# Two-layer compressed interaction network over gathered embeddings with an MLP head

A Trainium2 kernel in raw Bass, and a series of changes to it. Each change is traced through the code, then its result is given.

The kernel handles 512 samples in 16 chunks of 32. The gpsimd queue gathers embedding rows, the scalar and vector engines split them into high and low parts, and DMAs through a DRAM buffer place them in `x_parts` and `x_wide`. Layer 0 builds pair sums by matmul, squares them on the scalar engine and contracts them into `acc0`; layer 1 runs five steps per chunk, in which the vector engine forms products in a three-slot ring `z` and the tensor engine contracts them into `acc1`, four of the five steps from a high and a low part. Reduced features go to `feat_a` and `feat_b`, and a three-layer MLP runs on an early and a late range of columns. Each engine has its own instruction queue, and counted semaphores order all work between queues.

## The inputs

The reference program's inputs, by name, type and shape:

~~~text
dense_ctx: float32 [512, 16]
ids: int32 [512, 39]
tbl_0: float32 [12500, 16]
tbl_1: float32 [12500, 16]
tbl_2: float32 [1000, 16]
tbl_3: float32 [12500, 16]
tbl_4: float32 [1000, 16]
tbl_5: float32 [125000, 16]
tbl_6: float32 [12500, 16]
tbl_7: float32 [1250, 16]
tbl_8: float32 [1250, 16]
tbl_9: float32 [12500, 16]
tbl_10: float32 [1250, 16]
tbl_11: float32 [125000, 16]
tbl_12: float32 [12500, 16]
tbl_13: float32 [1000, 16]
tbl_14: float32 [1250, 16]
tbl_15: float32 [1250, 16]
tbl_16: float32 [1250, 16]
tbl_17: float32 [12500, 16]
tbl_18: float32 [12500, 16]
tbl_19: float32 [125000, 16]
tbl_20: float32 [125000, 16]
tbl_21: float32 [1000, 16]
tbl_22: float32 [12500, 16]
tbl_23: float32 [12500, 16]
tbl_24: float32 [1000, 16]
tbl_25: float32 [1000, 16]
tbl_26: float32 [1250, 16]
tbl_27: float32 [125000, 16]
tbl_28: float32 [1250, 16]
tbl_29: float32 [1000, 16]
tbl_30: float32 [1250, 16]
tbl_31: float32 [1250, 16]
tbl_32: float32 [1250, 16]
tbl_33: float32 [1250, 16]
tbl_34: float32 [1000, 16]
tbl_35: float32 [125000, 16]
tbl_36: float32 [1000, 16]
tbl_37: float32 [1000, 16]
tbl_38: float32 [125000, 16]
W_top1: float32 [208, 512]
b_top1: float32 [512]
W_top2: float32 [512, 256]
b_top2: float32 [256]
W_top3: float32 [256, 1]
L0_rec_W0: float32 [1521, 128]
L0_rec_W1: float32 [2496, 128]
~~~

## The kernel

This version passes the check below.

~~~python
from contextlib import ExitStack
import numpy as np
import concourse.bass as bass
from concourse import mybir
ALU = mybir.AluOpType
ACT = mybir.ActivationFunctionType
AX = mybir.AxisListType
F32 = mybir.dt.float32
F32R = mybir.dt.float32r
I32 = mybir.dt.int32
U32 = mybir.dt.uint32
P = 128
B = 512
F = 39
D = 16
HALF = 64
CB = 32
N = CB * D
CHUNKS = B // CB
DENSE = 16
M1, M2 = 512, 256
STEP = 8
FR = F + 1
QUADS = 4
SLOTS = FR * CB // P
GW = SLOTS * D
T0 = 7
DUOS = [[0, 1], [2, 3], [4, 5], [6]]
ND = len(DUOS)
G = 5
T1 = G * QUADS
SPREAD = [0]
WIDE = [1, 2, 3, 4]
SPREAD_FROM = [0, 14, 16, 37]
WIDE_FROM = [[2, 6], [30, 33], [10, 18], [22, 26]]
WHOLE = 2
VT = (G - 1) * QUADS
VG = G - 1
RING = 3
RING0 = 2
BUFS = 3
def is_v(n):
    return n % G != WHOLE
def v_count(n):
    return n // G * VG + n % G + (n % G < WHOLE)
def slot1(g):
    return QUADS * (VG if g == WHOLE else g - (g > WHOLE))
def rows_of(f):
    return [2 * QUADS * (f - STEP * q) + 2 * q for q in range(QUADS) if 0 <= f - STEP * q < 2 * STEP]
def pairs():
    order = [(f, f) for f in range(F)] + [(i, j) for i in range(F) for j in range(i + 1, F)]
    return [order[P * t:P * t + P] for t in range(T0)]
def build(nc, ids, table, select, w0a, w0b, mix, w1, wt1, bt1, wt2, bt2, wt3, dense, out):
    with ExitStack() as ctx:
        def sb(name, shape, dt=F32):
            return ctx.enter_context(nc.sbuf_tensor(name, shape, dt))
        def ps(name, shape):
            return ctx.enter_context(nc.psum_tensor(name, shape, F32))
        def sem(name):
            return ctx.enter_context(nc.semaphore(name))
        ids_sb = sb("ids_sb", [P, 1 + CHUNKS, SLOTS], I32)
        rows_sb = sb("rows_sb", [P, CHUNKS, SLOTS], U32)
        found = sb("found", [P, BUFS, 3, GW])
        x_rows = nc.dram_tensor("x_rows", (BUFS, 3, FR, N), F32, kind="Internal")
        x_wide = sb("x_wide", [P, len(WIDE), QUADS * N])
        x_parts = sb("x_parts", [P, BUFS, N], F32R)
        select_sb = sb("select_sb", [P, T0 + len(SPREAD), P], F32R)
        w0 = sb("w0", [P, T0, P])
        mix_sb = sb("mix_sb", [P, T0, F])
        w1_sb = sb("w1_sb", [P, T1, P])
        w1_hi = sb("w1_hi", [P, VT, P], F32R)
        w1_lo = sb("w1_lo", [P, VT, P], F32R)
        squares = sb("squares", [P, RING0, 2, N])
        z = sb("z", [P, RING, QUADS, N])
        z_hi = sb("z_hi", [P, RING, QUADS, N], F32R)
        z_lo = sb("z_lo", [P, RING, QUADS, N], F32R)
        staging = z[:, :, :, :].rearrange("p r a n -> p (r a n)")
        select_in = staging[:, 0:(T0 + len(SPREAD)) * P]
        w0b_sb = staging[:, (T0 + len(SPREAD)) * P:(2 * T0 + len(SPREAD)) * P]
        h = sb("h", [P, 2, N])
        direct = sb("direct", [HALF, N])
        cur1 = sb("cur1", [P, N])
        feat_a = sb("feat_a", [P, B])
        feat_b = sb("feat_b", [HALF + DENSE, B])
        wt1a_sb = sb("wt1a_sb", [P, M1])
        wt1b_sb = sb("wt1b_sb", [HALF + DENSE, M1])
        wt2_sb = sb("wt2_sb", [P, M1 // P, M2])
        wt3_sb = sb("wt3_sb", [P, M2 // P])
        bt1_sb = sb("bt1_sb", [P, M1 // P])
        bt2_sb = sb("bt2_sb", [P, M2 // P])
        y_sb = sb("y_sb", [1, B])
        spread = ps("spread", [P, QUADS, N])
        sums = ps("sums", [P, 2, N])
        acc0 = ps("acc0", [P, N])
        acc1 = ps("acc1", [P, N])
        hid1_sb = sb("hid1_sb", [P, M1 // P, B])
        hid1 = [hid1_sb[:, m, :] for m in range(M1 // P)]
        hid2 = [z[:, 2, m, :] for m in range(M2 // P)]
        hid1_acc = [sums[:, 0, :], sums[:, 1, :], acc0[:, :], spread[:, 0, :]]
        hid2_acc = [spread[:, 1 + m, :] for m in range(M2 // P)]
        y_acc = spread[0:1, 3, :]
        early, late = slice(0, B - 2 * CB), slice(B - 2 * CB, B)
        ids_in = sem("ids_in")
        select_in_done = sem("select_in_done")
        w0_in = sem("w0_in")
        mix_in = sem("mix_in")
        w1_in = sem("w1_in")
        mlp_in = sem("mlp_in")
        rows_ready = sem("rows_ready")
        select_ready = sem("select_ready")
        w0_ready = sem("w0_ready")
        mixed = sem("mixed")
        w1_hi_ready = sem("w1_hi_ready")
        w1_lo_ready = sem("w1_lo_ready")
        gathered = [sem(f"gathered_{b}") for b in range(BUFS)]
        found_hi_done = sem("found_hi_done")
        found_lo_done = sem("found_lo_done")
        rows_out = [sem(f"rows_out_{b}") for b in range(BUFS)]
        placed = [sem(f"placed_{b}") for b in range(BUFS)]
        wide_in = [sem(f"wide_in_{i}") for i in range(len(WIDE))]
        summed = sem("summed")
        squared = sem("squared")
        contracted0 = sem("contracted0")
        h_ready = sem("h_ready")
        evicted0 = sem("evicted0")
        reduced0 = sem("reduced0")
        spread_done = sem("spread_done")
        multiplied = sem("multiplied")
        half_multiplied = sem("half_multiplied")
        hi_done = sem("hi_done")
        half_hi_done = sem("half_hi_done")
        lo_done = sem("lo_done")
        contracted1_hi = sem("contracted1_hi")
        contracted1 = sem("contracted1")
        evicted1 = sem("evicted1")
        reduced1 = sem("reduced1")
        hid1_done = sem("hid1_done")
        hid1_relu = sem("hid1_relu")
        hid2_done = sem("hid2_done")
        hid2_relu = sem("hid2_relu")
        y_done = sem("y_done")
        y_ready = sem("y_ready")
        out_done = sem("out_done")
        def uses(c):
            return c // BUFS + 1
        def place(queue, c, half):
            b = c % BUFS
            queue.wait_ge(rows_out[b], 16 * uses(c))
            start = x_rows[b, half, 0, 0:1]
            queue.dma_start(x_parts[half:P:2, b, :].bitcast(F32),
                            bass.AP(start.tensor, start.offset, [[N, 2 * STEP], [STEP * N, QUADS], [1, N]])
                            ).then_inc(placed[b], 16)
        block = ctx.enter_context(nc.Block())
        @block.sync
        def _(sp):
            def lay_out(c):
                b = c % BUFS
                sp.wait_ge(found_lo_done, c + 1)
                start = x_rows[b, 0, 0, 0:1]
                sp.dma_start(bass.AP(start.tensor, start.offset, [[GW, P], [FR * N, 3], [1, GW]]),
                             found[:, b, :, :]).then_inc(rows_out[b], 16)
            def widen(c, i):
                if c:
                    sp.wait_ge(multiplied, G * (c - 1) + WIDE[i] + 1)
                def spread_row(parts, t, f, count):
                    sp.dma_start(x_wide[parts, i, t * N:(t + count) * N],
                                 x_rows[c % BUFS, 2, f:f + count, :].rearrange("f n -> (f n)").unsqueeze(0)
                                 .to_broadcast([parts.stop - parts.start, count * N])).then_inc(wide_in[i], 16)
                middle, outer = WIDE_FROM[i]
                spread_row(slice(32, 96), 0, middle, QUADS)
                if WIDE[i] == WHOLE:
                    spread_row(slice(0, 32), 0, middle, 1)
                    spread_row(slice(0, 32), 1, outer + 1, QUADS - 1)
                else:
                    spread_row(slice(0, 32), 0, outer, QUADS)
                spread_row(slice(96, P), 0, outer, QUADS)
            def bring(c):
                if c >= BUFS:
                    sp.wait_ge(placed[c % BUFS], 32 * uses(c - BUFS))
                    sp.wait_ge(multiplied, G * (c - BUFS + 1))
                lay_out(c)
                if c >= BUFS:
                    sp.wait_ge(spread_done, len(SPREAD) * (c - BUFS + 1))
                    sp.wait_ge(summed, ND * (c - BUFS + 1))
                place(sp, c, 0)
                if c:
                    place(sp, c, 1)
            sp.dma_start(ids_sb[:, :, :], ids).then_inc(ids_in, 16)
            sp.dma_start(w0[:, :, :], w0a).then_inc(w0_in, 16)
            sp.dma_start(w0b_sb, w0b).then_inc(w0_in, 16)
            sp.dma_start(w1_sb[:, :, :], w1).then_inc(w1_in, 16)
            bring(0)
            widen(0, 0)
            widen(0, 1)
            bring(1)
            widen(0, 2)
            widen(0, 3)
            widen(1, 0)
            widen(1, 1)
            bring(2)
            widen(1, 2)
            widen(1, 3)
            for dst, src in ((wt1a_sb[:, :], wt1[HALF:HALF + P, :]),
                             (wt1b_sb[0:HALF, :], wt1[0:HALF, :]),
                             (wt1b_sb[HALF:, :], wt1[HALF + P:, :]),
                             (wt2_sb[:, :, :], wt2), (wt3_sb[:, :], wt3), (bt1_sb[:, :], bt1),
                             (bt2_sb[:, :], bt2), (feat_b[HALF:, :], dense)):
                sp.dma_start(dst, src).then_inc(mlp_in, 16)
            for c in range(1, CHUNKS - 1):
                if c + 2 < CHUNKS:
                    bring(c + 2)
                for i in range(len(WIDE)):
                    widen(c + 1, i)
            sp.wait_ge(y_ready, 1)
            sp.dma_start(out, y_sb[:, :]).then_inc(out_done, 16)
            sp.wait_ge(out_done, 16)
        @block.gpsimd
        def _(pool):
            for c in range(CHUNKS):
                b = c % BUFS
                if c < 2:
                    pool.wait_ge(rows_ready, c + 1)
                if c >= BUFS:
                    pool.wait_ge(rows_out[b], 16 * uses(c - BUFS))
                for s in range(SLOTS):
                    pool.indirect_dma_start(
                        out=found[:, b, 2, s * D:s * D + D], out_offset=None, in_=table,
                        in_offset=bass.IndirectOffsetOnAxis(ap=rows_sb[:, c, s:s + 1], axis=0)
                    ).then_inc(gathered[b], 16)
        @block.scalar
        def _(act):
            def split(c):
                b = c % BUFS
                act.wait_ge(gathered[b], 16 * SLOTS * uses(c))
                nc.scalar.activation(found[:, b, 0, :].bitcast(F32R), found[:, b, 2, :],
                                     ACT.Copy).then_inc(found_hi_done, 1)
            def square(q):
                n = len(DUOS[q % ND])
                rows = slice(0, P) if n == 2 else slice(HALF, P)
                act.wait_ge(summed, q + 1)
                if q >= RING0:
                    act.wait_ge(contracted0, q - RING0 + 1)
                nc.scalar.activation(squares[rows, q % RING0, 0:n, :], sums[rows, 0:n, :], ACT.Square).then_inc(squared, 1)
            def evict0(c):
                par = c % 2
                act.wait_ge(contracted0, ND * (c + 1))
                if c >= 2:
                    act.wait_ge(multiplied, G * (c - 1))
                nc.scalar.activation(h[0:HALF, par, :], acc0[0:HALF, :], ACT.Relu, scale=0.5).then_inc(h_ready, 1)
                nc.scalar.activation(h[HALF:P, par, :], acc0[0:HALF, :], ACT.Relu, scale=0.5).then_inc(h_ready, 1)
                if c:
                    act.wait_ge(reduced0, c)
                nc.scalar.activation(direct[:, :], acc0[HALF:P, :], ACT.Relu, scale=0.5).then_inc(evicted0, 1)
            def evict1(c):
                act.wait_ge(contracted1, G * (c + 1))
                if c:
                    act.wait_ge(reduced1, c)
                nc.scalar.activation(cur1[:, :], acc1[:, :], ACT.Relu).then_inc(evicted1, 1)
            def high_part(n):
                act.wait_ge(multiplied, n + 1)
                if n >= RING and is_v(n - RING):
                    act.wait_ge(lo_done, v_count(n - RING))
                    act.wait_ge(contracted1_hi, v_count(n - RING))
                nc.scalar.activation(z_hi[:, n % RING], z[:, n % RING], ACT.Copy).then_inc(hi_done, 1)
            def hid1_act(m, batch):
                if m == 0 and batch == early:
                    act.wait_ge(mlp_in, 16 * 8)
                act.wait_ge(hid1_done, m + 1 + (M1 // P if batch == late else 0))
                nc.scalar.activation(hid1[m][:, batch], hid1_acc[m][:, batch], ACT.Relu,
                                     bias=bt1_sb[:, m:m + 1]).then_inc(hid1_relu, 1)
            def hid2_act(m, batch):
                if m == 0 and batch == early:
                    act.wait_ge(contracted1, G * CHUNKS - 2)
                act.wait_ge(hid2_done, m + 1 + (M2 // P if batch == late else 0))
                nc.scalar.activation(hid2[m][:, batch], hid2_acc[m][:, batch], ACT.Relu,
                                     bias=bt2_sb[:, m:m + 1]).then_inc(hid2_relu, 1)
            act.wait_ge(ids_in, 16)
            act.dma_start(select_in, select).then_inc(select_in_done, 16)
            act.dma_start(mix_sb[:, :, :], mix).then_inc(mix_in, 16)
            act.wait_ge(select_in_done, 16)
            nc.scalar.activation(select_sb[:, :, :].rearrange("p t m -> p (t m)"), select_in,
                                 ACT.Copy).then_inc(select_ready, 1)
            act.wait_ge(w1_in, 16)
            nc.scalar.activation(w1_hi[:, :, :], w1_sb[:, 0:VT, :], ACT.Copy).then_inc(w1_hi_ready, 1)
            split(0)
            place(act, 0, 1)
            for d in range(ND):
                square(d)
            split(1)
            evict0(0)
            act.wait_ge(half_multiplied, 1)
            nc.scalar.activation(z_hi[:, 0, 0:2], z[:, 0, 0:2], ACT.Copy).then_inc(half_hi_done, 1)
            act.wait_ge(multiplied, 1)
            nc.scalar.activation(z_hi[:, 0, 2:], z[:, 0, 2:], ACT.Copy).then_inc(hi_done, 1)
            for c in range(CHUNKS):
                for g in range(G):
                    n = G * c + g
                    if g == 0 and c < 2:
                        square(ND * (c + 1))
                    if g == 0 and c:
                        evict1(c - 1)
                    if n == 0:
                        high_part(1)
                    if g == 0 and c < 2:
                        square(ND * (c + 1) + 1)
                    if g < 2 and c + 1 < CHUNKS:
                        square(ND * (c + 1) + 2 + g)
                    if g > 2 and 0 < c < CHUNKS - 2:
                        square(ND * (c + 2) + g - 3)
                    if 0 < n < G * CHUNKS - 1 and is_v(n + 1):
                        high_part(n + 1)
                    if g == 2 and c + 1 < CHUNKS:
                        evict0(c + 1)
                    if g == 1 and c + 2 < CHUNKS:
                        split(c + 2)
                    if c == CHUNKS - 1 and g < M1 // P:
                        hid1_act(g, early)
            for m in range(M2 // P):
                hid2_act(m, early)
            evict1(CHUNKS - 1)
            for m in range(M1 // P):
                hid1_act(m, late)
            for m in range(M2 // P):
                hid2_act(m, late)
            act.wait_ge(y_done, 2)
            nc.scalar.activation(y_sb[:, :], y_acc, ACT.Copy).then_inc(y_ready, 1)
        @block.vector
        def _(dve):
            def split(c):
                b = c % BUFS
                dve.wait_ge(found_hi_done, c + 1)
                nc.vector.tensor_tensor(found[:, b, 1, :].bitcast(F32R), found[:, b, 2, :], found[:, b, 0, :],
                                        ALU.subtract).then_inc(found_lo_done, 1)
            def multiply(n):
                c, g = n // G, n % G
                if g == 0:
                    dve.wait_ge(h_ready, 2 * (c + 1))
                if g in SPREAD:
                    dve.wait_ge(spread_done, len(SPREAD) * c + SPREAD.index(g) + 1)
                    x = spread[:, :, :]
                else:
                    dve.wait_ge(wide_in[WIDE.index(g)], 16 * (4 if g == WHOLE else 3) * (c + 1))
                    x = x_wide[:, WIDE.index(g), :].rearrange("p (t n) -> p t n", n=N)
                if n >= RING and is_v(n - RING):
                    dve.wait_ge(lo_done, v_count(n - RING))
                elif n >= RING:
                    dve.wait_ge(contracted1, n - RING + 1)
                nc.vector.tensor_tensor(z[:, n % RING], x,
                                        h[:, c % 2, :].unsqueeze(1).to_broadcast([P, QUADS, N]),
                                        ALU.mult).then_inc(multiplied, 1)
            def low_part(n):
                dve.wait_ge(hi_done, v_count(n))
                if n >= RING and is_v(n - RING):
                    dve.wait_ge(contracted1, n - RING + 1)
                nc.vector.tensor_tensor(z_lo[:, n % RING], z[:, n % RING], z_hi[:, n % RING],
                                        ALU.subtract).then_inc(lo_done, 1)
            def reduce0(c):
                dve.wait_ge(evicted0, c + 1)
                nc.vector.tensor_reduce(feat_b[0:HALF, c * CB:c * CB + CB],
                                        direct[:, :].rearrange("p (b d) -> p b d", d=D), AX.X,
                                        ALU.add).then_inc(reduced0, 1)
            def reduce1(c):
                dve.wait_ge(evicted1, c + 1)
                nc.vector.tensor_reduce(feat_a[:, c * CB:c * CB + CB],
                                        cur1[:, :].rearrange("p (b d) -> p b d", d=D), AX.X,
                                        ALU.add).then_inc(reduced1, 1)
            dve.wait_ge(ids_in, 16)
            nc.vector.tensor_tensor(rows_sb[:, 0, :], ids_sb[:, 1, :], ids_sb[:, 0, :], ALU.add).then_inc(rows_ready, 1)
            nc.vector.tensor_tensor(rows_sb[:, 1:, :], ids_sb[:, 2:, :],
                                    ids_sb[:, 0:1, :].to_broadcast([P, CHUNKS - 1, SLOTS]),
                                    ALU.add).then_inc(rows_ready, 1)
            dve.wait_ge(w0_in, 32)
            nc.vector.tensor_tensor(w0[:, :, :], w0[:, :, :], w0b_sb.rearrange("p (t m) -> p t m", m=P),
                                    ALU.add).then_inc(w0_ready, 1)
            dve.wait_ge(mixed, 1)
            nc.vector.tensor_copy(w0[0:F, 0, :], acc1[0:F, 0:P]).then_inc(w0_ready, 1)
            split(0)
            dve.wait_ge(w1_hi_ready, 1)
            nc.vector.tensor_tensor(w1_lo[:, :, :], w1_sb[:, 0:VT, :], w1_hi[:, :, :],
                                    ALU.subtract).then_inc(w1_lo_ready, 1)
            dve.wait_ge(select_ready, 1)
            split(1)
            dve.wait_ge(h_ready, 2)
            dve.wait_ge(spread_done, 1)
            nc.vector.tensor_tensor(z[:, 0, 0:2], spread[:, 0:2, :],
                                    h[:, 0, :].unsqueeze(1).to_broadcast([P, 2, N]), ALU.mult).then_inc(half_multiplied, 1)
            nc.vector.tensor_tensor(z[:, 0, 2:], spread[:, 2:, :],
                                    h[:, 0, :].unsqueeze(1).to_broadcast([P, 2, N]), ALU.mult).then_inc(multiplied, 1)
            for c in range(CHUNKS):
                for g in range(G):
                    n = G * c + g
                    if g == G - 1 and 0 < c < CHUNKS - 1:
                        reduce0(c + 1)
                        reduce1(c - 1)
                    if n + 1 < G * CHUNKS:
                        multiply(n + 1)
                    if is_v(n):
                        low_part(n)
                    if n == 2:
                        reduce0(0)
                        split(2)
                    if n == G + 1:
                        reduce0(1)
                    if g == 1 and 0 < c < CHUNKS - 2:
                        split(c + 2)
                    if g == 1 and c == CHUNKS - 1:
                        reduce1(c - 1)
            reduce1(CHUNKS - 1)
        @block.tensor
        def _(pe):
            def add_up(q):
                c = q // ND
                if q % ND == 0:
                    pe.wait_ge(placed[c % BUFS], 32 * uses(c))
                if q:
                    pe.wait_ge(squared, q)
                for a, t in enumerate(DUOS[q % ND]):
                    last = nc.tensor.matmul(sums[:, a, :], select_sb[:, t, :], x_parts[:, c % BUFS, :],
                                            start=True, stop=True)
                last.then_inc(summed, 1)
            def keep_busy(acc, count):
                for _ in range(count):
                    nc.tensor.matmul(acc[:, :], select_sb[:, 0, :],
                                     select_sb[:, 0:N // P, :].rearrange("p t m -> p (t m)"), start=True, stop=True)
            def contract0(q):
                c, d = q // ND, q % ND
                if d == 0 and c:
                    pe.wait_ge(evicted0, c)
                pe.wait_ge(squared, q + 1)
                rows = slice(0, P) if d < ND - 1 else slice(HALF, P)
                for a, t in enumerate(DUOS[d]):
                    last = nc.tensor.matmul(acc0[:, :], w0[rows, t, :], squares[rows, q % RING0, a, :],
                                            start=(t == 0), stop=(t == T0 - 1))
                last.then_inc(contracted0, 1)
            def spread_out(n):
                c, i = n // G, SPREAD.index(n % G)
                if i:
                    pe.wait_ge(multiplied, G * c + SPREAD[i - 1] + 1)
                elif c:
                    pe.wait_ge(multiplied, G * (c - 1) + SPREAD[-1] + 1)
                for q in range(QUADS):
                    rows = slice(32 * q, 32 * q + 32)
                    last = nc.tensor.matmul(spread[:, q, :], select_sb[rows, T0 + i, :], x_parts[rows, c % BUFS, :],
                                            start=True, stop=True)
                last.then_inc(spread_done, 1)
            def contract1_hi(n):
                c, g, r = n // G, n % G, n % RING
                if g == 0 and c:
                    pe.wait_ge(evicted1, c)
                pe.wait_ge(*((hi_done, v_count(n)) if n else (half_hi_done, 1)))
                for a in range(QUADS):
                    t = slot1(g) + a
                    if n == 0 and a == 2:
                        pe.wait_ge(hi_done, 1)
                    nc.tensor.matmul(acc1[:, :], w1_hi[:, t, :], z_hi[:, r, a, :], start=(t == 0), stop=False)
                    last = nc.tensor.matmul(acc1[:, :], w1_lo[:, t, :], z_hi[:, r, a, :], start=False, stop=False)
                last.then_inc(contracted1_hi, 1)
            def contract1_lo(n):
                g, r = n % G, n % RING
                pe.wait_ge(lo_done, v_count(n))
                for a in range(QUADS):
                    last = nc.tensor.matmul(acc1[:, :], w1_hi[:, slot1(g) + a, :], z_lo[:, r, a, :],
                                            start=False, stop=(g == G - 1 and a == QUADS - 1))
                last.then_inc(contracted1, 1)
            def contract1_whole(n, beside):
                r = n % RING
                pe.wait_ge(multiplied, n + 1)
                nc.tensor.matmul(acc1[:, :], w1_sb[0:HALF, VT, :], z[0:HALF, r, 0, :], start=False, stop=False)
                if beside is not None:
                    contract0(beside)
                for a in range(1, QUADS):
                    last = nc.tensor.matmul(acc1[:, :], w1_sb[:, VT + a, :], z[:, r, a, :],
                                            start=False, stop=False)
                last.then_inc(contracted1, 1)
            def hid1_of(m, batch):
                cols = slice(m * P, m * P + P)
                if m == 0 and batch == early:
                    pe.wait_ge(mlp_in, 16 * 8)
                    pe.wait_ge(reduced0, CHUNKS - 2)
                    pe.wait_ge(reduced1, CHUNKS - 2)
                    pe.wait_ge(squared, ND * CHUNKS)
                if m == 2 and batch == early:
                    pe.wait_ge(evicted0, CHUNKS)
                if m == 3 and batch == early:
                    pe.wait_ge(multiplied, G * (CHUNKS - 1) + SPREAD[-1] + 1)
                if batch == late:
                    pe.wait_ge(hid1_relu, m + 1)
                nc.tensor.matmul(hid1_acc[m][:, batch], wt1b_sb[:, cols], feat_b[:, batch],
                                 start=True, stop=False)
                nc.tensor.matmul(hid1_acc[m][:, batch], wt1a_sb[:, cols], feat_a[:, batch],
                                 start=False, stop=True).then_inc(hid1_done, 1)
            def hid2_of(m, batch):
                if batch == late:
                    pe.wait_ge(hid2_relu, m + 1)
                for k in range(M1 // P):
                    if m == 0:
                        pe.wait_ge(hid1_relu, k + 1 + (M1 // P if batch == late else 0))
                    last = nc.tensor.matmul(hid2_acc[m][:, batch], wt2_sb[:, k, m * P:m * P + P], hid1[k][:, batch],
                                            start=(k == 0), stop=(k == M1 // P - 1))
                last.then_inc(hid2_done, 1)
            def y_of(batch):
                for k in range(M2 // P):
                    pe.wait_ge(hid2_relu, k + 1 + (M2 // P if batch == late else 0))
                    last = nc.tensor.matmul(y_acc[:, batch], wt3_sb[:, k:k + 1], hid2[k][:, batch],
                                            start=(k == 0), stop=(k == M2 // P - 1))
                last.then_inc(y_done, 1)
            pe.wait_ge(select_ready, 1)
            pe.wait_ge(w0_ready, 1)
            pe.wait_ge(mix_in, 16)
            for t in range(T0):
                last = nc.tensor.matmul(acc1[0:F, 0:P], mix_sb[:, t, :], w0[:, t, :],
                                        start=(t == 0), stop=(t == T0 - 1))
            last.then_inc(mixed, 1)
            pe.wait_ge(found_hi_done, 1)
            keep_busy(acc0, 21)
            add_up(0)
            spread_out(0)
            pe.wait_ge(w0_ready, 2)
            for d in range(ND):
                if d + 1 < ND:
                    add_up(d + 1)
                contract0(d)
            keep_busy(acc1, 14)
            pe.wait_ge(w1_in, 16)
            pe.wait_ge(w1_lo_ready, 1)
            add_up(ND)
            contract1_hi(0)
            add_up(ND + 1)
            contract0(ND)
            contract1_lo(0)
            contract1_hi(1)
            add_up(ND + 2)
            contract0(ND + 1)
            contract1_lo(1)
            add_up(ND + 3)
            contract0(ND + 2)
            contract1_whole(2, ND + 3)
            spread_out(G)
            contract1_hi(3)
            contract1_lo(3)
            contract1_hi(4)
            for c in range(1, CHUNKS):
                for g in range(G):
                    n = G * c + g
                    if n == G:
                        add_up(2 * ND)
                    if g == 0:
                        contract1_lo(n - 1)
                    if n == G:
                        add_up(2 * ND + 1)
                        contract0(2 * ND)
                    if (n + 2) % G in SPREAD and n + 2 < G * CHUNKS:
                        spread_out(n + 2)
                    if g < 2 and c + 1 < CHUNKS:
                        add_up(ND * (c + 1) + 2 + g)
                        contract0(ND * (c + 1) + 1 + g)
                    if g > 2 and c + 2 < CHUNKS:
                        add_up(ND * (c + 2) + g - 3)
                    if g == G - 1 and c + 2 < CHUNKS:
                        contract0(ND * (c + 2))
                    if n >= G * (CHUNKS - 1) - 1:
                        m = n - G * (CHUNKS - 1) + 1
                        if m < M1 // P:
                            hid1_of(m, early)
                        else:
                            hid2_of(m - M1 // P, early)
                    if g and is_v(n - 1):
                        contract1_lo(n - 1)
                    if n and is_v(n):
                        contract1_hi(n)
                    elif n:
                        contract1_whole(n, ND * (c + 1) + ND - 1 if c + 1 < CHUNKS else None)
            contract1_lo(G * CHUNKS - 1)
            y_of(early)
            pe.wait_ge(reduced0, CHUNKS)
            pe.wait_ge(reduced1, CHUNKS)
            for m in range(M1 // P):
                hid1_of(m, late)
            for m in range(M2 // P):
                hid2_of(m, late)
            y_of(late)
def layout(inputs):
    ids = np.ascontiguousarray(inputs["ids"]).astype(np.int32)
    tables = [np.ascontiguousarray(inputs[f"tbl_{f}"]) for f in range(F)]
    fields = list(range(F)) + [F - 1]
    starts = np.cumsum([0] + [t.shape[0] for t in tables])[fields].astype(np.int32)
    by_slot = np.zeros((P, 1 + CHUNKS, SLOTS), np.int32)
    by_slot[:, 0] = np.repeat(starts, CB).reshape(P, SLOTS)
    for c in range(CHUNKS):
        by_slot[:, 1 + c] = ids[c * CB:c * CB + CB, fields].T.reshape(P, SLOTS)
    from_w0 = np.asarray(inputs["L0_rec_W0"]).reshape(F, F, P)
    w0a, w0b = np.zeros((2, T0 * P, P), np.float32)
    select = np.zeros((P, T0 + len(SPREAD), P), np.float32)
    mix = np.zeros((T0 * P, F), np.float32)
    for t, tile_pairs in enumerate(pairs()):
        for r, (i, j) in enumerate(tile_pairs, HALF if t == T0 - 1 else 0):
            w0a[t * P + r] = from_w0[i, j]
            if i != j:
                w0b[t * P + r] = from_w0[j, i]
            for f in (i, j):
                row = rows_of(f)[0]
                select[row:row + 2, t, r] = 1.0
                mix[t * P + r, f] = -1.0 if i != j else 2.0
    w1 = np.zeros((P, T1, P), np.float32)
    from_w1 = np.asarray(inputs["L0_rec_W1"]).reshape(F, HALF, P)
    for i, g in enumerate(SPREAD):
        for q in range(QUADS):
            for a in range(2):
                f = SPREAD_FROM[q] + 2 * i + a
                row = [r for r in rows_of(f) if r // 32 == q][0]
                select[row:row + 2, T0 + i, HALF * a:HALF * a + HALF] = 1.0
                w1[HALF * a:HALF * a + HALF, slot1(g) + q] = from_w1[f]
    for i, g in enumerate(WIDE):
        middle, outer = WIDE_FROM[i]
        for k in range(QUADS):
            first = g == WHOLE and k == 0
            for p in range(HALF if first else P):
                f = (middle if first or 32 <= p < 96 else outer) + k
                w1[p, slot1(g) + k] = from_w1[f, p % HALF]
    def by_tile(a):
        return np.ascontiguousarray(a.reshape(T0, P, -1).transpose(1, 0, 2))
    return {
        "ids": by_slot,
        "table": np.concatenate(tables),
        "select": select.reshape(P, (T0 + len(SPREAD)) * P),
        "w0a": by_tile(w0a),
        "w0b": by_tile(w0b).reshape(P, T0 * P),
        "mix": by_tile(mix),
        "w1": w1,
        "wt1": np.asarray(inputs["W_top1"]),
        "bt1": np.ascontiguousarray(np.asarray(inputs["b_top1"]).reshape(M1 // P, P).T),
        "wt2": np.ascontiguousarray(np.asarray(inputs["W_top2"]).reshape(M1 // P, P, M2).transpose(1, 0, 2)),
        "bt2": np.ascontiguousarray(np.asarray(inputs["b_top2"]).reshape(M2 // P, P).T),
        "wt3": np.ascontiguousarray(np.asarray(inputs["W_top3"]).reshape(M2 // P, P).T),
        "dense": np.ascontiguousarray(np.asarray(inputs["dense_ctx"]).T),
    }
def kernel(**inputs):
    import concourse.bacc as bacc
    from concourse.bass_utils import run_bass_kernel_spmd
    nc = bacc.Bacc("TRN2", target_bir_lowering=False, num_devices=1)
    arrays, args = {}, []
    for name, a in layout(inputs).items():
        arrays[f"in_{name}_dram"] = a
        args.append(nc.dram_tensor(f"in_{name}_dram", a.shape, mybir.dt.from_np(a.dtype), kind="ExternalInput").ap())
    args.append(nc.dram_tensor("out_0_dram", (1, B), F32, kind="ExternalOutput").ap())
    build(nc, *args)
    got = run_bass_kernel_spmd(nc, [arrays], core_ids=[0]).results[0]["out_0_dram"]
    return got.reshape(B, 1)
~~~

## The check

Each version is built for the chip and then run in the instruction-level simulator with its race detector on. The run must end, and the outputs must be finite and agree with the reference within bounds. A version can fail by a data race (a PSUM bank conflict among them), a semaphore race, a deadlock, NaN or inf, wrong values, a read of memory that it has not written, or a refusal by the build. The simulator fills memory that was never written with NaN and refuses most reads of bytes that still belong to an earlier tile.

## Change 1, to the kernel above

~~~diff
--- before.py
+++ after.py
@@ -482,7 +482,7 @@
                 if m == 2 and batch == early:
                     pe.wait_ge(evicted0, CHUNKS)
                 if m == 3 and batch == early:
-                    pe.wait_ge(multiplied, G * (CHUNKS - 1) + SPREAD[-1] + 1)
+                    pe.wait_ge(multiplied, G * CHUNKS)
                 if batch == late:
                     pe.wait_ge(hid1_relu, m + 1)
                 nc.tensor.matmul(hid1_acc[m][:, batch], wt1b_sb[:, cols], feat_b[:, batch],
@@ -504,7 +504,6 @@
                     last = nc.tensor.matmul(y_acc[:, batch], wt3_sb[:, k:k + 1], hid2[k][:, batch],
                                             start=(k == 0), stop=(k == M2 // P - 1))
                 last.then_inc(y_done, 1)
-            pe.wait_ge(select_ready, 1)
             pe.wait_ge(w0_ready, 1)
             pe.wait_ge(mix_in, 16)
             for t in range(T0):
~~~

The change raises the `multiplied` count that `hid1_of(3, early)` waits for to `G * CHUNKS` and removes the tensor queue's opening wait on `select_ready`. Two things are to be checked: whether `multiplied` can reach `G * CHUNKS` without any tensor instruction queued behind that wait, and whether the remaining wait on `found_hi_done` orders the write of `select_sb` before its first matmul read.

In the tensor loop `hid1_of(m, early)` has m = n - 74, so m = 3 falls at n = 77. `G * CHUNKS` is 80, the count that `multiply(79)` completes. That multiply waits for `lo_done` 62 from `low_part(76)`, which needs `contracted1` 74 from `contract1_lo(73)` at n = 74, and `hi_done` 62 from `high_part(76)`, queued on scalar ahead of `hid1_act(0, early)`. The vector queue also passes `reduce1(14)`; through `evict1(14)` it needs `contracted1` 75, from `contract1_lo(74)` at n = 75. Every tensor instruction in the chain precedes the wait, so the count reaches 80.

`select_sb` is written by the scalar activation that increments `select_ready`. The opening tensor matmuls read only `mix_sb` and `w0`. The first read of `select_sb` is in `keep_busy(acc0, 21)`, behind `pe.wait_ge(found_hi_done, 1)`. The scalar `split(0)` makes that increment later on the same queue. The Trainium skill's page "PSUM — Partial Sum Buffer" calls ScalarE's queue strict FIFO and says that engine-attached updates fire on completion, so the write comes first.

Verdict: it passes the check.

Result: the version passed the check.

## Change 2, to the kernel above

This one passes the check and is taken as given; a later change starts from it.

~~~diff
--- before.py
+++ after.py
@@ -186,9 +186,13 @@
                 if c:
                     place(sp, c, 1)
             sp.dma_start(ids_sb[:, :, :], ids).then_inc(ids_in, 16)
-            sp.dma_start(w0[:, :, :], w0a).then_inc(w0_in, 16)
-            sp.dma_start(w0b_sb, w0b).then_inc(w0_in, 16)
             sp.dma_start(w1_sb[:, :, :], w1).then_inc(w1_in, 16)
+            for dst, src in ((wt1a_sb[:, :], wt1[HALF:HALF + P, :]),
+                             (wt1b_sb[0:HALF, :], wt1[0:HALF, :]),
+                             (wt1b_sb[HALF:, :], wt1[HALF + P:, :]),
+                             (wt2_sb[:, :, :], wt2), (wt3_sb[:, :], wt3), (bt1_sb[:, :], bt1),
+                             (bt2_sb[:, :], bt2), (feat_b[HALF:, :], dense)):
+                sp.dma_start(dst, src).then_inc(mlp_in, 16)
             bring(0)
             widen(0, 0)
             widen(0, 1)
@@ -200,12 +204,6 @@
             bring(2)
             widen(1, 2)
             widen(1, 3)
-            for dst, src in ((wt1a_sb[:, :], wt1[HALF:HALF + P, :]),
-                             (wt1b_sb[0:HALF, :], wt1[0:HALF, :]),
-                             (wt1b_sb[HALF:, :], wt1[HALF + P:, :]),
-                             (wt2_sb[:, :, :], wt2), (wt3_sb[:, :], wt3), (bt1_sb[:, :], bt1),
-                             (bt2_sb[:, :], bt2), (feat_b[HALF:, :], dense)):
-                sp.dma_start(dst, src).then_inc(mlp_in, 16)
             for c in range(1, CHUNKS - 1):
                 if c + 2 < CHUNKS:
                     bring(c + 2)
@@ -276,6 +274,8 @@
                                      bias=bt2_sb[:, m:m + 1]).then_inc(hid2_relu, 1)
             act.wait_ge(ids_in, 16)
             act.dma_start(select_in, select).then_inc(select_in_done, 16)
+            act.dma_start(w0[:, :, :], w0a).then_inc(w0_in, 16)
+            act.dma_start(w0b_sb, w0b).then_inc(w0_in, 16)
             act.dma_start(mix_sb[:, :, :], mix).then_inc(mix_in, 16)
             act.wait_ge(select_in_done, 16)
             nc.scalar.activation(select_sb[:, :, :].rearrange("p t m -> p (t m)"), select_in,
@@ -389,22 +389,20 @@
             for c in range(CHUNKS):
                 for g in range(G):
                     n = G * c + g
-                    if g == G - 1 and 0 < c < CHUNKS - 1:
-                        reduce0(c + 1)
-                        reduce1(c - 1)
                     if n + 1 < G * CHUNKS:
                         multiply(n + 1)
+                    if n == 2:
+                        split(2)
                     if is_v(n):
                         low_part(n)
-                    if n == 2:
+                    if n == 0:
                         reduce0(0)
-                        split(2)
-                    if n == G + 1:
-                        reduce0(1)
                     if g == 1 and 0 < c < CHUNKS - 2:
                         split(c + 2)
-                    if g == 1 and c == CHUNKS - 1:
+                    if g == 1 and c:
                         reduce1(c - 1)
+                    if g == G - 1 and c + 1 < CHUNKS:
+                        reduce0(c + 1)
             reduce1(CHUNKS - 1)
         @block.tensor
         def _(pe):
@@ -504,15 +502,14 @@
                     last = nc.tensor.matmul(y_acc[:, batch], wt3_sb[:, k:k + 1], hid2[k][:, batch],
                                             start=(k == 0), stop=(k == M2 // P - 1))
                 last.then_inc(y_done, 1)
-            pe.wait_ge(select_ready, 1)
             pe.wait_ge(w0_ready, 1)
             pe.wait_ge(mix_in, 16)
             for t in range(T0):
                 last = nc.tensor.matmul(acc1[0:F, 0:P], mix_sb[:, t, :], w0[:, t, :],
                                         start=(t == 0), stop=(t == T0 - 1))
             last.then_inc(mixed, 1)
-            pe.wait_ge(found_hi_done, 1)
-            keep_busy(acc0, 21)
+            pe.wait_ge(select_ready, 1)
+            keep_busy(acc0, 36)
             add_up(0)
             spread_out(0)
             pe.wait_ge(w0_ready, 2)
~~~

## Change 3, on top of change 2

This one passes the check and is taken as given; a later change starts from it.

~~~diff
--- before.py
+++ after.py
@@ -93,13 +93,12 @@
         sums = ps("sums", [P, 2, N])
         acc0 = ps("acc0", [P, N])
         acc1 = ps("acc1", [P, N])
-        hid1_sb = sb("hid1_sb", [P, M1 // P, B])
-        hid1 = [hid1_sb[:, m, :] for m in range(M1 // P)]
-        hid2 = [z[:, 2, m, :] for m in range(M2 // P)]
+        hid1 = [z[:, 2, m, :] for m in range(M1 // P)]
+        hid2 = [z[:, 0, m, :] for m in range(M2 // P)]
         hid1_acc = [sums[:, 0, :], sums[:, 1, :], acc0[:, :], spread[:, 0, :]]
         hid2_acc = [spread[:, 1 + m, :] for m in range(M2 // P)]
         y_acc = spread[0:1, 3, :]
-        early, late = slice(0, B - 2 * CB), slice(B - 2 * CB, B)
+        early, late = slice(0, B - CB), slice(B - CB, B)
         ids_in = sem("ids_in")
         select_in_done = sem("select_in_done")
         w0_in = sem("w0_in")
@@ -263,6 +262,7 @@
             def hid1_act(m, batch):
                 if m == 0 and batch == early:
                     act.wait_ge(mlp_in, 16 * 8)
+                    act.wait_ge(contracted1, G * CHUNKS - 2)
                 act.wait_ge(hid1_done, m + 1 + (M1 // P if batch == late else 0))
                 nc.scalar.activation(hid1[m][:, batch], hid1_acc[m][:, batch], ACT.Relu,
                                      bias=bt1_sb[:, m:m + 1]).then_inc(hid1_relu, 1)
@@ -474,8 +474,8 @@
                 cols = slice(m * P, m * P + P)
                 if m == 0 and batch == early:
                     pe.wait_ge(mlp_in, 16 * 8)
-                    pe.wait_ge(reduced0, CHUNKS - 2)
-                    pe.wait_ge(reduced1, CHUNKS - 2)
+                    pe.wait_ge(reduced0, CHUNKS)
+                    pe.wait_ge(reduced1, CHUNKS - 1)
                     pe.wait_ge(squared, ND * CHUNKS)
                 if m == 2 and batch == early:
                     pe.wait_ge(evicted0, CHUNKS)
@@ -555,24 +555,22 @@
                         add_up(ND * (c + 2) + g - 3)
                     if g == G - 1 and c + 2 < CHUNKS:
                         contract0(ND * (c + 2))
-                    if n >= G * (CHUNKS - 1) - 1:
-                        m = n - G * (CHUNKS - 1) + 1
-                        if m < M1 // P:
+                    if c == CHUNKS - 1 and g >= 2:
+                        for m in [[0], [1], [2, 3]][g - 2]:
                             hid1_of(m, early)
-                        else:
-                            hid2_of(m - M1 // P, early)
                     if g and is_v(n - 1):
                         contract1_lo(n - 1)
                     if n and is_v(n):
                         contract1_hi(n)
                     elif n:
                         contract1_whole(n, ND * (c + 1) + ND - 1 if c + 1 < CHUNKS else None)
+            hid2_of(0, early)
             contract1_lo(G * CHUNKS - 1)
-            y_of(early)
-            pe.wait_ge(reduced0, CHUNKS)
+            hid2_of(1, early)
             pe.wait_ge(reduced1, CHUNKS)
             for m in range(M1 // P):
                 hid1_of(m, late)
+            y_of(early)
             for m in range(M2 // P):
                 hid2_of(m, late)
             y_of(late)
~~~

## Change 4, on top of change 3

~~~diff
--- before.py
+++ after.py
@@ -185,13 +185,9 @@
                 if c:
                     place(sp, c, 1)
             sp.dma_start(ids_sb[:, :, :], ids).then_inc(ids_in, 16)
+            sp.dma_start(w0[:, :, :], w0a).then_inc(w0_in, 16)
+            sp.dma_start(w0b_sb, w0b).then_inc(w0_in, 16)
             sp.dma_start(w1_sb[:, :, :], w1).then_inc(w1_in, 16)
-            for dst, src in ((wt1a_sb[:, :], wt1[HALF:HALF + P, :]),
-                             (wt1b_sb[0:HALF, :], wt1[0:HALF, :]),
-                             (wt1b_sb[HALF:, :], wt1[HALF + P:, :]),
-                             (wt2_sb[:, :, :], wt2), (wt3_sb[:, :], wt3), (bt1_sb[:, :], bt1),
-                             (bt2_sb[:, :], bt2), (feat_b[HALF:, :], dense)):
-                sp.dma_start(dst, src).then_inc(mlp_in, 16)
             bring(0)
             widen(0, 0)
             widen(0, 1)
@@ -203,6 +199,12 @@
             bring(2)
             widen(1, 2)
             widen(1, 3)
+            for dst, src in ((wt1a_sb[:, :], wt1[HALF:HALF + P, :]),
+                             (wt1b_sb[0:HALF, :], wt1[0:HALF, :]),
+                             (wt1b_sb[HALF:, :], wt1[HALF + P:, :]),
+                             (wt2_sb[:, :, :], wt2), (wt3_sb[:, :], wt3), (bt1_sb[:, :], bt1),
+                             (bt2_sb[:, :], bt2), (feat_b[HALF:, :], dense)):
+                sp.dma_start(dst, src).then_inc(mlp_in, 16)
             for c in range(1, CHUNKS - 1):
                 if c + 2 < CHUNKS:
                     bring(c + 2)
@@ -267,15 +269,11 @@
                 nc.scalar.activation(hid1[m][:, batch], hid1_acc[m][:, batch], ACT.Relu,
                                      bias=bt1_sb[:, m:m + 1]).then_inc(hid1_relu, 1)
             def hid2_act(m, batch):
-                if m == 0 and batch == early:
-                    act.wait_ge(contracted1, G * CHUNKS - 2)
                 act.wait_ge(hid2_done, m + 1 + (M2 // P if batch == late else 0))
                 nc.scalar.activation(hid2[m][:, batch], hid2_acc[m][:, batch], ACT.Relu,
                                      bias=bt2_sb[:, m:m + 1]).then_inc(hid2_relu, 1)
             act.wait_ge(ids_in, 16)
             act.dma_start(select_in, select).then_inc(select_in_done, 16)
-            act.dma_start(w0[:, :, :], w0a).then_inc(w0_in, 16)
-            act.dma_start(w0b_sb, w0b).then_inc(w0_in, 16)
             act.dma_start(mix_sb[:, :, :], mix).then_inc(mix_in, 16)
             act.wait_ge(select_in_done, 16)
             nc.scalar.activation(select_sb[:, :, :].rearrange("p t m -> p (t m)"), select_in,
@@ -313,11 +311,12 @@
                         evict0(c + 1)
                     if g == 1 and c + 2 < CHUNKS:
                         split(c + 2)
-                    if c == CHUNKS - 1 and g < M1 // P:
-                        hid1_act(g, early)
-            for m in range(M2 // P):
-                hid2_act(m, early)
+                    if c == CHUNKS - 1 and g > 2:
+                        for m in [[0, 1], [2, 3]][g - 3]:
+                            hid1_act(m, early)
+            hid2_act(0, early)
             evict1(CHUNKS - 1)
+            hid2_act(1, early)
             for m in range(M1 // P):
                 hid1_act(m, late)
             for m in range(M2 // P):
@@ -389,20 +388,22 @@
             for c in range(CHUNKS):
                 for g in range(G):
                     n = G * c + g
+                    if g == G - 1 and 0 < c < CHUNKS - 1:
+                        reduce0(c + 1)
+                        reduce1(c - 1)
                     if n + 1 < G * CHUNKS:
                         multiply(n + 1)
-                    if n == 2:
-                        split(2)
                     if is_v(n):
                         low_part(n)
-                    if n == 0:
+                    if n == 2:
                         reduce0(0)
+                        split(2)
+                    if n == G + 1:
+                        reduce0(1)
                     if g == 1 and 0 < c < CHUNKS - 2:
                         split(c + 2)
-                    if g == 1 and c:
+                    if g == 1 and c == CHUNKS - 1:
                         reduce1(c - 1)
-                    if g == G - 1 and c + 1 < CHUNKS:
-                        reduce0(c + 1)
             reduce1(CHUNKS - 1)
         @block.tensor
         def _(pe):
@@ -480,7 +481,7 @@
                 if m == 2 and batch == early:
                     pe.wait_ge(evicted0, CHUNKS)
                 if m == 3 and batch == early:
-                    pe.wait_ge(multiplied, G * (CHUNKS - 1) + SPREAD[-1] + 1)
+                    pe.wait_ge(multiplied, G * CHUNKS)
                 if batch == late:
                     pe.wait_ge(hid1_relu, m + 1)
                 nc.tensor.matmul(hid1_acc[m][:, batch], wt1b_sb[:, cols], feat_b[:, batch],
@@ -502,6 +503,7 @@
                     last = nc.tensor.matmul(y_acc[:, batch], wt3_sb[:, k:k + 1], hid2[k][:, batch],
                                             start=(k == 0), stop=(k == M2 // P - 1))
                 last.then_inc(y_done, 1)
+            pe.wait_ge(select_ready, 1)
             pe.wait_ge(w0_ready, 1)
             pe.wait_ge(mix_in, 16)
             for t in range(T0):
~~~

The change returns the `w0` and `mlp_in` loads and the vector order to the base kernel's arrangement, regroups the final activations, drops `hid2_act`'s `contracted1` wait, and raises `hid1_of(3, early)`'s `multiplied` count. Two things are to be checked: whether `multiplied` can reach `G * CHUNKS` while the tensor queue waits there, and whether `hid2_act` writes `z[:, 0]` only after `low_part`'s last read of it.

`hid1_of(3, early)` stands at n = 79 on the tensor queue and awaits `multiplied` 80, made by `multiply(79)` in vector iteration 78, ahead of `low_part(78)`. That multiply needs `lo_done` 62 from `low_part(76)`, which rests on `high_part(76)` and on `contracted1` 74. `reduce1(14)` before it needs `evicted1` 15, and so `contracted1` 75, made by `contract1_lo(74)` at n = 75. `high_part(76)` is ahead of every `hid1_act` on scalar. Nothing in this chain is queued behind the tensor wait, so 80 is reached.

Step 78 is the last in `z[:, 0]`. `high_part(78)` reads it earlier on the scalar queue, and `low_part(78)` reads it on vector and raises `lo_done` to 63. `contract1_lo(78)` at n = 79 waits for 63, and `hid2_of(0, early)` follows after the loop. Matmuls complete in program order, so `hid2_done` 1 comes after the vector read. `hid2_act(0, early)` waits for that count, and `hid2_act(1, early)` follows it on the same queue. Both writes come after the last read.

Verdict: it passes the check.

Result: the version passed the check.

## Change 5, to the kernel above

~~~diff
--- before.py
+++ after.py
@@ -380,6 +380,8 @@
                                     ALU.subtract).then_inc(w1_lo_ready, 1)
             dve.wait_ge(select_ready, 1)
             split(1)
+            dve.wait_ge(contracted0, ND)
+            nc.vector.tensor_scalar(h[HALF:P, 0, :], acc0[0:HALF, :], 0.5, 0.0, ALU.mult, ALU.max).then_inc(h_ready, 1)
             dve.wait_ge(h_ready, 2)
             dve.wait_ge(spread_done, 1)
             nc.vector.tensor_tensor(z[:, 0, 0:2], spread[:, 0:2, :],
~~~

The change adds a vector instruction that computes `h[HALF:P, 0, :]` from `acc0` and increments `h_ready`, while `evict0` stays as it was. Two things are to be checked: whether each `h_ready` count of `2 * (c + 1)` awaited in `multiply` still means that both halves of that chunk's `h` are written, and whether the scalar and vector accesses to `h[HALF:P, 0, :]` and `acc0` are ordered.

`evict0(c)` adds two to `h_ready`, and the new `nc.vector.tensor_scalar` adds one more in chunk 0. After chunk 0 the count is 3, while chunk 1's `multiply` waits for 4. The first activation of `evict0(1)` alone reaches that, before the one that writes `h[HALF:P, 1, :]`. The count no longer means that both halves are written; this is a fault, but it acts only once `h_ready` is consumed.

The new instruction reads `acc0[0:HALF, :]` after `dve.wait_ge(contracted0, ND)`, a count of 4. The first activation of `evict0(0)` reads the same rows after `act.wait_ge(contracted0, ND * (c + 1))`, also 4. The vector `split(1)` places the new read after scalar's `split(1)`, which stands just before `evict0(0)`, and no wait on either side orders the two reads. `acc0` is 512 fp32 columns, one 2 KiB bank, and both reads cover partitions 0 to 63. The Trainium skill's page "PSUM — Partial Sum Buffer" counts two engines reading one bank and quadrant together as a collision that can return wrong data. The conflict arises at these first reads, ahead of the doubly written `h[HALF:P, 0, :]` and the shifted count.

Verdict: it fails with a data race.

Result: the version failed with a data race.

~~~text
PsumBankConflict: PSUM bank conflict (core 0): Activation READ(acc0) and the earlier DVE READ(acc0) both use PSUM bank 6, partitions 0-31, and nothing orders them: the earlier instruction is DVE instruction #8 and engine Activation is only synchronized with DVE instructions through #5. Two engines may not access one 2048-byte PSUM bank within the same 32-partition quadrant at the same time, reads included and whether or not their bytes overlap (here partitions 0-63 on DVE and 0-63 on Activation): the bank is one single-ported RAM per partition and the hardware does not arbitrate. On trn2 the NEFF runs to completion and NRT reports TRAINIUM_NC_ERROR_TYPE_PSUM_COLLISION (NRT_EXEC_COMPLETED_WITH_ERR, code 1004), a colliding read can return corrupted data and a colliding Activation or DVE write is mostly dropped; measured for every pairing of a PE write, an Activation read or write and a DVE read or write in one block, clean across quadrants and across banks. Order the two with a semaphore wait, or put them on different banks. (neuron-cc's scheduler fences such pairs, in a pass concourse does not run; Tile serializes the accesses to each PSUM bank.)
[cut]
~~~
